# A change to a kernel

A Trainium2 kernel in Tile. Each change is traced through the code before it is run; then its result is given, and at the end why.

## The kernel

This version passes the check below. Parts that the changes do not touch are left out, as marked.

~~~python
from contextlib import ExitStack, contextmanager
from functools import partial
import numpy as np
import concourse.bass as bass
import concourse.tile as tile
from concourse import mybir
from concourse._compat import with_exitstack
from concourse.masks import make_identity
F32 = mybir.dt.float32
I32 = mybir.dt.int32
AF = mybir.ActivationFunctionType
ALU = mybir.AluOpType
AX = mybir.AxisListType
PSUM = bass.MemoryType.PSUM
P = 128
S = 512
D = 256
S2 = 64
NT = S // P
KC = D // P
# ... lines 21 to 26 left out
def _pipeline(units, stages, later=None, pieces=1):
    units = list(units)
# ... lines 29 to 33 left out
        for _ in range(pieces):
# ... lines 35 to 39 left out
def decoder_kernel(ctx: ExitStack, tc: tile.TileContext, a: dict, out: bass.AP):
    nc = tc.nc
    NB = a["x"].shape[0]
    NE = a["mo_w1"].shape[0]
# ... lines 44 to 48 left out
    pe, act, dve, pool, sp = nc.tensor, nc.scalar, nc.vector, nc.gpsimd, nc.sync
    const = ctx.enter_context(tc.tile_pool(name="const", bufs=1))
    ring = ctx.enter_context(tc.tile_pool(name="ring", bufs=8))
    work = ctx.enter_context(tc.tile_pool(name="work", bufs=2))
    pp = {}
    @contextmanager
    def psum(name, s, t, o):
        pool_of = partial(tc.tile_pool, space=PSUM, reuse_waits="tile")
# ... lines 57 to 63 left out
    def phase(name):
        return tc.tile_pool(name=name, bufs=2, side="right", reuse_waits="tile")
    def slot(name):
        return ring.tile([P, SLOT], F32, tag="slot", name=name)
    def s_tile(name):
        return pp["s"].tile([P, 2, 512], F32, tag="s", name=name)
    def t_tile(name):
        return pp["t"].tile([P, 4, P], F32, tag="t", name=name)
    def o_tile(name):
        return pp["o"].tile([P, 512], F32, tag="o", name=name)
    def u_tile(name):
        return t_tile(name).rearrange("p i n -> p (i n)") if pp["one"] else o_tile(name)
# ... lines 76 to 82 left out
    ident = const.tile([P, P], F32, name="ident")
# ... lines 84 to 86 left out
    one = const.tile([1, 1], F32, name="one")
# ... lines 88 to 97 left out
    xs = [const.tile([P, NT, D], F32, name=f"x{b}") for b in range(NB)]
    def load_x(b):
        sp.dma_start(out=xs[b], in_=a["x"][b].rearrange("(i p) d -> p i d", p=P))
    load_x(0)
    def rows(w):
        return w.rearrange("(c p) n -> p c n", p=P)
# ... lines 104 to 115 left out
    sp.dma_start(out=wkT, in_=rows(a["l0_wkT"]))
    sp.dma_start(out=wvT, in_=rows(a["l0_wvT"]))
    sp.dma_start(out=wdown, in_=rows(a["l0_wdown"]))
    sp.dma_start(out=wq0, in_=rows(a["l0_wq"]))
    sp.dma_start(out=wupk[0:64], in_=a["l0_wupk"])
    sp.dma_start(out=wupv[0:64], in_=a["l0_wupv"])
    sp.dma_start(out=fall, in_=a["decay"][0].partition_broadcast(P))
    sp.dma_start(out=rise, in_=a["decay"][S - 1].partition_broadcast(P))
# ... lines 124 to 126 left out
    sp.dma_start(out=decay, in_=a["decay"].rearrange("(i p) n -> p i n", p=P))
    sp.dma_start(out=wo0, in_=rows(a["l0_wo"]))
# ... lines 129 to 132 left out
    sp.dma_start(out=wup, in_=rows(a["ff_wexp"]))
    sp.dma_start(out=wdnT, in_=rows(a["ff_wconT"]))
    upb = const.tile([P, 8], F32, name="upb")
    sp.dma_start(out=upb, in_=a["ff_upb"].rearrange("(c p) -> p c", p=P))
    dnb = const.tile([P, D], F32, name="dnb")
    dnb2 = work.tile([P, D], F32, tag="r", name="dnb2", bufs=1)
    sp.dma_start(out=dnb, in_=a["ff_bcon"].partition_broadcast(P))
    sp.dma_start(out=dnb2, in_=a["ff_dbias"].partition_broadcast(P))
    bo1 = const.tile([P, D], F32, name="bo1")
    sp.dma_start(out=bo1, in_=a["xa_bo"].partition_broadcast(P))
    ctxT = const.tile([P, KC, NB * S2], F32, name="ctxT")
    sp.dma_start(out=ctxT, in_=rows(a["ctxT"]))
    small = const.tile([P, 16], F32, name="small")
    sp.dma_start(out=small, in_=a["small"])
    hmask, rev = small[:, 0:8], small[:, 8:16]
    def transposed(dst, src, width=D):
        for c in range(width // P):
            t = t_tile("tT")
# ... lines 151 to 153 left out
    def x_transposed(b):
        xT = work.tile([P, KC, S], F32, tag="xT", name="xT")
        transposed(xT, xs[b])
        return xT
    def norm_tiles():
        return [work.tile([P, NT, n], F32, tag=tag, name=tag) for tag, n in (("st", 6), ("mv", 2))]
# ... lines 160 to 173 left out
        def scaling(held=lambda instruction: instruction):
# ... lines 175 to 189 left out
    def r_tile():
        return work.tile([P, NT, D], F32, tag="r", name="r", bufs=1)
# ... lines 192 to 214 left out
        return ph.tile([P, 2, n], F32, tag="p", name="p", bufs=bufs)
    def pt_tile(bufs=2):
        return ph.tile([P, 2, NT, P], F32, tag="pt", name="pt", bufs=bufs)
    def col(name, n):
        return work.tile([P, n], F32, tag=name, name=name, bufs=4)
    def masked_softmax(s, p, m, n, scale, sums, at):
        nm = col("nm", 2)
        for j in range(2):
            dve.tensor_tensor_reduce(
# ... lines 224 to 226 left out
                scale=-scale,
# ... lines 228 to 232 left out
        for j in range(2):
            act.activation(
                p[:, j, 0:n], p[:, j, 0:n], AF.Exp,
                bias=nm[:, j : j + 1], scale=-1.0, accum_out=sums[:, at + j : at + j + 1],
# ... lines 237 to 243 left out
    def butterfly_ops(bfly, bias_row, ahead=4):
# ... lines 245 to 275 left out
        waiting, coefs, last = [], 0, None
        for fetch, run, mult in stages():
            waiting.append((fetch and fetch(), run, mult))
            coefs += fetch is not None
            while coefs == ahead:
                w, run, mult = waiting.pop(0)
                if w is not None:
                    last, coefs = w, coefs - 1
                run(*([last] if mult else []))
                yield
        for w, run, mult in waiting:
            last = w if w is not None else last
            run(*([last] if mult else []))
            yield
    live = {}
    def nothing(*_):
        pass
    def l0_prepare(b):
        def turn(c):
            if c == 0:
                live["xT", b] = work.tile([P, KC, S], F32, tag="xT", name="xT")
            t = t_tile("tT")
# ... lines 298 to 300 left out
        def latent():
            xT = live["xT", b]
            latT = work.tile([P, S], F32, tag="lat", name="lat")
# ... lines 304 to 321 left out
    def l0_bank(name):
        return t_tile(name).rearrange("p i n -> p (i n)")
# ... lines 324 to 327 left out
        act.activation(k, s, AF.Identity, bias=aug)
# ... lines 329 to 344 left out
    def l0_maxima(b, g, i):
        q, k = live["q", b, g], live["k", b, g]
        mx = live["mx", b, g]
# ... lines 348 to 352 left out
        def most(heads):
            for h in heads:
                dve.tensor_tensor_reduce(
# ... lines 356 to 358 left out
                    scale=1.0,
# ... lines 360 to 395 left out
        live[name, b, g] = t
    def l0_probs(b, g, kt):
        kr, kf, qf, qr = [live[name, b, g] for name in ("kr", "kf", "qf", "qr")]
        diag = live["diag", b, g]
        keys = slice(kt * P, (kt + 1) * P)
        s2 = [s_tile("s_st") for _ in range(2)]
        heads = [(s2[h // 2][:, h % 2, :], h, slice(32 * h, 32 * h + 32)) for h in range(4)]
        if kt > 0:
            for s, h, r in heads:
                pe.matmul(s[:, 0 : kt * P], lhsT=kf[r, keys], rhs=qr[r, 0 : kt * P], start=True, stop=True)
        if kt < NT - 1:
            for s, h, r in heads:
                pe.matmul(s[:, (kt + 1) * P : S], lhsT=kr[r, keys], rhs=qf[r, (kt + 1) * P : S], start=True, stop=True)
        for s, h, r in heads:
            pe.transpose(s[:, keys], diag[:, kt, h, :], ident)
        pts = []
        for s in s2:
            pt = ph.tile([P, 2, S], F32, tag="pt", name="pt", bufs=2)
            act.activation(pt, s, AF.Exp, scale=1.0 / 16.0)
            pts.append(pt)
        live["pt", b, g, kt] = pts
    def l0_values(b, g, kt):
        pts = live.pop(("pt", b, g, kt))
        if kt == 0:
            live["o", b, g] = o_tile("o_pv")
        v, o = vaug[b % 2], live["o", b, g]
        for h in range(4):
            n = (4 * g + h) * 17
            pe.matmul(
                o[32 * h : 32 * h + 32, :],
                lhsT=v[:, kt, n : n + 32],
                rhs=pts[h // 2][:, h % 2, :],
                start=(kt == 0),
                stop=(kt == NT - 1),
            )
        if kt == NT - 1:
            oT = ph.tile([P, S], F32, tag="oT", name="oT", bufs=1)
            act.copy(oT, live.pop(("o", b, g)))
# ... lines 434 to 436 left out
    def l0_finish(b, g):
        if g == 0:
            live["att", b] = work.tile([P, NT, D], F32, tag="att", name="att")
        oT, att = live.pop(("oT", b, g)), live["att", b]
        t = t_tile("tO")
        for i in range(NT):
            pe.transpose(t[:, i, :], oT[:, i * P : (i + 1) * P], ident)
        t = t.rearrange("p i (h n) -> p i h n", n=32)
        rsum = col("rsum", 16).rearrange("p (i h) -> p i h", i=NT)
        dve.reciprocal(rsum, t[:, :, :, 16])
        dve.tensor_tensor(
            att[:, :, g * 64 : (g + 1) * 64].rearrange("p i (h n) -> p i h n", h=4),
            t[:, :, :, 0:16],
            rsum.unsqueeze(3).to_broadcast([P, NT, 4, 16]),
            ALU.mult,
        )
    def l0_output(b):
        made = {}
        def turn(c):
            if c == 0:
                if b == NB - 1:
                    made["aT"] = work.tile([P, KC, S], F32, tag="xT", name="aT")
# ... lines 459 to 461 left out
            t = t_tile("tT")
            for i in range(NT):
                pe.transpose(t[:, i, :], live["att", b][:, i, c * P : (c + 1) * P], ident)
            act.copy(aT[:, c, :], t.rearrange("p i n -> p (i n)"))
        def product(i2):
# ... lines 467 to 469 left out
            o = t_tile("o_out").rearrange("p (j i) n -> p j (i n)", j=2)
# ... lines 471 to 476 left out
            dve.tensor_tensor(r[:, 2 * i2 : 2 * i2 + 2, :], o, xs[b][:, 2 * i2 : 2 * i2 + 2, :], ALU.add)
            if b == NB - 1:
                statistics(made["norm"], r, (2 * i2, 2 * i2 + 1))
                if i2 == 1:
                    normed(xs[b], r, on_act=True, then=ends, norm=made["norm"])
        def scaled_parts():
# ... lines 483 to 488 left out
            yield
            yield
            statistics(made["norm"], r, (2, 3))
            yield
            ve = work.tile([P, NT], F32, tag="ve", name="ve")
            rs = work.tile([P, NT], F32, tag="rs", name="rs")
            dve.tensor_scalar(ve, mv[:, :, 1], LN_EPS, None, ALU.add)
            pool.tensor_tensor(rs, ve, mhalf, ALU.pow)
            yield
            dve.scalar_tensor_tensor(ve, mv[:, :, 0], -1.0, rs, ALU.mult, ALU.mult)
            yield
            for i in range(NT):
# ... lines 501 to 506 stand in the diff
        pool.memset(mneg, 0.0)
        for n in range(2):
            pool.memset(vaug[n], 1.0)
        scored = slot("scored").rearrange("p (h n) -> p h n", h=4)
        diags = [slot(f"diag{i}").rearrange("p (i h n) -> p i h n", i=NT, h=4) for i in range(2)]
        bias_row = bfly.tile([1, 1024], F32, name="bias_row")
# ... lines 513 to 518 stand in the diff
        with tc.manual_schedule(engines=ALL):
            turn0, turn1, latent, values0, values1 = l0_prepare(0)
            turn0()
            turn1()
            dve.tensor_tensor(wkT, wkT, wvT, ALU.add)
            pool.memset(wlat[:, :, 64:P], 0.0)
            o = o_tile("o_wlat")
            for c in range(KC):
                for k in range(KC):
                    pe.matmul(
                        o[:, c * 64 : (c + 1) * 64],
                        lhsT=wkT[:, k, c * P : (c + 1) * P],
                        rhs=wdown[:, k, :],
                        start=(k == 0),
                        stop=(k == KC - 1),
                    )
            act.copy(wlat[:, :, 0:64], o[:, 0 : KC * 64].rearrange("p (c n) -> p c n", c=KC))
            latent()
            l0_project(*units[0])
            for name in ("kr", "kf"):
                l0_scaled(*units[0], name)
            for i, piece in enumerate((values0, partial(l0_project, *units[1]), values1, nothing)):
                whole(*units[0], i)
                piece()
            l0_query(*units[2])
            l0_most(*units[0])
# ... lines 545 to 551 stand in the diff
                    maxima = [(*units[1], i) for i in range(NT)] + maxima
                ahead = units[n + 3] if n + 3 < len(units) else None
                after = units[n + 1] if n + 1 < len(units) else None
                if g == 0:
                    before = l0_prepare(b + 1) if b + 1 < NB else [nothing] * 5
                turn0, turn1, latent, values0, values1 = before
                turned0, turned1, product0, product1, scaled_parts = output or [nothing] * 4 + [None]
                close = {kt: [] for kt in range(NT)}
                wide = {kt: [] for kt in range(NT)}
                shift_at = 1 if n else 2
                if after:
                    close[shift_at].append(partial(l0_shift, *after))
                if n:
                    close[2].append(partial(l0_finish, *units[n - 1]))
                if ahead:
                    wide[1].append(partial(l0_query, *ahead))
                    wide[2].append(partial(l0_key, *ahead))
                if n == 0:
                    wide[0].append(partial(l0_key, *units[2]))
                    close[0].append(turn0)
                    close[1].append(turn1)
                elif g == 0:
                    wide[0].append(turn0)
                    wide[3].append(turn1)
                elif g == 1:
                    close[0].append(turned0)
                    wide[0].append(latent)
                    wide[3].append(turned1)
                elif g == 2:
                    wide[0].append(product0)
                    wide[3].append(values0)
# ... lines 583 to 594 stand in the diff
                        l0_values(*units[n - 1], NT - 1)
                    for piece in close[kt]:
                        piece()
                    rest[0]()
                    if after and kt == shift_at - 1 and n:
                        l0_most(*after)
                    next(parts, None)
# ... lines 602 to 612 stand in the diff
                        l0_most(*after)
                    if kt == 2 and n and g == 0:
                        output = l0_output(b - 1)
                    if (g, kt) == (2, 0) and scaled_parts:
# ... lines 617 to 707 stand in the diff
            live["pt", b] = ph.tile([P, 8, S], F32, tag="pt", name="pt", bufs=1)
        pt = live["pt", b]
        for c in range(2):
# ... lines 711 to 717 stand in the diff
        for c in range(KC):
# ... lines 719 to 725 stand in the diff
                )
        oT = ph.tile([P, KC, S], F32, tag="oT", name="oT", bufs=1)
        for c in range(KC):
            act.copy(oT[:, c, :], s[:, c, :])
# ... lines 730 to 741 stand in the diff
        for i in range(NT):
            dve.reciprocal(
                rsum[:, i, :].rearrange("p (c r e) -> p c r e", c=KC, r=4),
                sums[:, i, :].rearrange("p (r c e) -> p c r e", c=KC, r=4),
            )
        rx = ph.tile([P, NT, D], F32, tag="rx", name="rx", bufs=1)
        for i2 in range(2):
            t = t_tile("tO")
            for j in range(2):
                i = 2 * i2 + j
                for c in range(KC):
                    pe.transpose(t[:, 2 * j + c, :], oT[:, c, i * P : (i + 1) * P], ident)
            two = slice(2 * i2, 2 * i2 + 2)
            dve.tensor_tensor(
                rx[:, two, :].rearrange("p i (h n) -> p (i h) n", n=16),
                t.rearrange("p i (h n) -> p (i h) n", n=16),
                rsum[:, two, :].rearrange("p i h -> p (i h)").unsqueeze(2).to_broadcast([P, 32, 16]),
                ALU.mult,
            )
            (pool if b else dve).tensor_tensor(rx[:, two, :], rx[:, two, :], xs[b][:, two, :], ALU.add)
        normed(xs[b], rx, on_act=True, then=backs)
    pieces, backs, ends, pluses = [], [], [], []
    def ffn(b):
        xT = turned_x(b, ph.tile([P, KC, S], F32, tag="xF", name="xF", bufs=1))
        made = {}
        def up(f):
            s = o_tile("s_h") if f % 2 else t_tile("s_h").rearrange("p i n -> p (i n)")
            for c in range(KC):
                pe.matmul(
                    s,
                    lhsT=wup[:, c, f * P : (f + 1) * P],
                    rhs=xT[:, c, :],
                    start=(c == 0),
                    stop=(c == KC - 1),
                )
            act.activation(gates[f], s, AF.Gelu, bias=upb[:, f : f + 1])
        def plus():
            made["xb"] = work.tile([P, NT, D], F32, tag="att", name="xb")
            pool.tensor_tensor(made["xb"], xs[b], dnb.unsqueeze(1).to_broadcast([P, NT, D]), ALU.add)
        def down(n):
            if n == 0:
                made["r"] = r_tile()
            xb, r = made["xb"], made["r"]
            i, half = n // 2, n % 2
            i2, j = i // 2, i % 2
            if j == 0 and half == 0:
                made["o"] = (t_tile("o_out").rearrange("p i n -> p (i n)") if i2 else o_tile("o_out")).rearrange(
                    "p (i n) -> p i n", i=2
                )
            for f in range(4 * half, 4 * half + 4):
                pe.matmul(
                    made["o"][:, j, :],
                    lhsT=gates[f][:, i * P : (i + 1) * P],
                    rhs=wdn[:, f, :],
                    start=(f == 0),
                    stop=(f == 7),
                )
            if j == 0 or half == 0:
                return
            two = slice(2 * i2, 2 * i2 + 2)
            dve.tensor_tensor(r[:, two, :], made["o"], xb[:, two, :], ALU.add)
            if i2 == 1:
                normed(xs[b], r, on_act=True, then=ends)
        pluses.append(plus)
# ... lines 806 to 820 stand in the diff
            for j in range(4):
                pe.transpose(t[:, j, :], wdnT[:, j % 2, (f + j // 2) * P : (f + j // 2 + 1) * P], ident)
            act.copy(wdn[:, f : f + 2, :].rearrange("p f n -> p (f n)"), t.rearrange("p j n -> p (j n)"))
        steps_ = [(b, i) for b in range(NB) for i in range(NT)]
        turn0, turn1, product0, product1, _ = unfinished
        def some(n):
            for _ in range(n):
                if pieces:
                    pieces.pop(0)()
# ... lines 830 to 865 stand in the diff
                l0x_back(b - 1)
            some(2)
            if i == 0:
                l0x_values(b - 1)
            if n < len(steps_):
# ... lines 871 to 890 stand in the diff
    def big_tile(name, bufs=1):
        return ph.tile([P, 8, S], F32, tag="big", name=name, bufs=bufs)
    dram = ctx.enter_context(tc.tile_pool(name="dram", bufs=1, space=bass.MemoryType.DRAM))
    rows_in = dram.tile([NE * REGION, ROW], F32, name="rows_in")
    total = dram.tile([NB * S + P, D], F32, name="total")
    keep = ctx.enter_context(tc.tile_pool(name="routing", bufs=1))
    inumbers = keep.tile([P, NB * NT + NE], I32, name="inumbers")
    numbers = keep.tile([P, NB * NT + NE], F32, name="numbers")
    tokens_at = keep.tile([P, NB * NT + 1], F32, name="tokens_at")
    pool.iota(inumbers[:, 0 : NB * NT + 1], pattern=[[P, NB * NT + 1]], base=0, channel_multiplier=1)
    dve.tensor_copy(tokens_at, inumbers[:, 0 : NB * NT + 1])
    zero = keep.tile([P, ROW], F32, name="zero")
# ... lines 903 to 905 left out
    for n in range(NE * REGION // (NT * P)):
        sp.dma_start(out=fills[n], in_=zero.unsqueeze(1).to_broadcast([P, NT, ROW]))
    def l1_turn(b, c):
        if c == 0:
            live["xT", b] = work.tile([P, KC, S], F32, tag="xT", name="xT")
        t = t_tile("tT")
        for i in range(NT):
            pe.transpose(t[:, i, :], xs[b][:, i, c * P : (c + 1) * P], ident)
        act.copy(live["xT", b][:, c, :], t.rearrange("p i n -> p (i n)"))
    def l1_latent(b):
        xT = live["xT", b]
        latT = work.tile([P, S], F32, tag="lat", name="lat")
        o = t_tile("o_lat").rearrange("p i n -> p (i n)")
        for k in range(KC):
            pe.matmul(o, lhsT=wkdT[:, k, :], rhs=xT[:, k, :], start=(k == 0), stop=(k == KC - 1))
        act.copy(latT, o)
        live["lat", b] = latT
    def l1_query(b, c):
        s = live["qk_of", b, c] = s_tile("s_q")
        for kc in range(KC):
            pe.matmul(
                s[:, 0, :],
                lhsT=wqT[:, kc, c * P : (c + 1) * P],
                rhs=live["xT", b][:, kc, :],
# ... lines 930 to 932 left out
    def l1_key(b, c):
        s = live["qk_of", b, c]
        pe.matmul(s[:, 1, :], lhsT=wkuT[:, c * P : (c + 1) * P], rhs=live["lat", b], start=True, stop=True)
    def l1_rope(b, c):
        s = live.pop(("qk_of", b, c))
        qk = ph.tile([P, 2, S], F32, tag="qk", name="qk")
        other = turned[:, c % 2]
        dve.tensor_tensor(other, s, cs[:, 1, :].unsqueeze(1).to_broadcast([P, 2, S]), ALU.mult)
        dve.tensor_tensor(qk, s, cs[:, 0, :].unsqueeze(1).to_broadcast([P, 2, S]), ALU.mult)
# ... lines 942 to 945 left out
    def l1_v(b, c):
        latT = live["lat", b]
        t = t_tile("t_v")
        for j in range(NT):
            pe.matmul(
                t[:, j, :], lhsT=latT[:, j * P : (j + 1) * P], rhs=wvuT[:, c * P : (c + 1) * P], start=True, stop=True
            )
        v = ph.tile([P, NT, P], F32, tag="vc", name="vc")
        act.copy(v, t)
        live["v", b, c] = v
    units = [(b, c) for b in range(NB) for c in range(8)]
# ... lines 957 to 959 left out
    def scaled(p, sums, n):
        rsum = col("rsum", 4)
        dve.reciprocal(rsum[:, 0:2], sums[:, 0:2])
# ... lines 963 to 966 left out
    def l1_scores(b, c):
        qk = live["qk", b, c]
        for m in range(3):
            if m == 0:
                ss = [t_tile("s_sc").rearrange("p i n -> p (i n)") for _ in range(2)]
            else:
                s = s_tile("s_sc")
                ss = [s[:, j, :] for j in range(2)]
            p = live["p", b, c, m] = ph.tile([P, 2, sum(i + 1 for i in GROUPS[m]) * P], F32, tag=f"p{m}", name="p")
            for i, at in zip(GROUPS[m], starts(m)):
                n = (i + 1) * P
                for j in range(2):
                    h = 64 * j
                    pe.matmul(
                        ss[j][:, at : at + n],
# ... lines 982 to 986 left out
                live["s", b, c, i] = [s[:, at : at + n] for s in ss], p[:, :, at : at + n], col("sums", 2), col("nm", 2)
        del live["qk", b, c]
    def l1_maxima(b, c, i):
        ss, p, _, nm = live["s", b, c, i]
        for j in range(2):
            dve.tensor_tensor_reduce(
# ... lines 993 to 995 left out
                scale=-1.0 / 8.0,
# ... lines 997 to 1001 left out
    def l1_exps(b, c, i, heads=(0, 1)):
        _, p, sums, nm = live["s", b, c, i]
# ... lines 1004 to 1007 left out
    def l1_scaling(b, c, i):
        _, p, sums, _ = live.pop(("s", b, c, i))
# ... lines 1010 to 1015 left out
    def l1_transposes(b, c, m):
        p = live.pop(("p", b, c, m))
        pt = pt_tile(bufs=3)
# ... lines 1019 to 1025 left out
    def l1_values(b, c):
        v = live.pop(("v", b, c))
        o = o_tile("o_pv")
        for m in BEHIND:
            pt = live.pop(("pt", b, c, m))
# ... lines 1031 to 1045 left out
    def l1_out(b):
# ... lines 1047 to 1057 left out
        def added(i2):
            two = slice(2 * i2, 2 * i2 + 2)
# ... lines 1060 to 1066 left out
        def scale(i2):
# ... lines 1068 to 1081 left out
    with phase("l1_self") as ph, tc.manual_schedule(engines=ALL):
# ... lines 1083 to 1089 left out
        output, kept = [], nothing
        for n in range(len(units) + 1):
# ... lines 1092 to 1143 left out
            if behind:
                kept = l1_values(*behind)
                if behind[1] == 7:
                    output = l1_out(behind[0])
# ... lines 1148 to 1163 left out
        sp.dma_start(out=dst, in_=rows(a[name]))
    NC2 = NB * S2
    HALF = (S + S2) // 2
# ... lines 1167 to 1179 left out
    def l1x_context_values(b):
# ... lines 1181 to 1183 left out
        both = work.tile([P, S], F32, tag="lat", name="both")
# ... lines 1185 to 1190 left out
    def l1x_share(b):
        live["xT", b] = work.tile([P, KC, S], F32, tag="xT", name="xT")
        for c in range(KC):
            t = t_tile("tT")
# ... lines 1195 to 1197 left out
    def l1x_project(b, c, what):
        xT = live["xT", b]
# ... lines 1200 to 1227 left out
    def l1x_scores(b, c, i):
        q, k = live["q", b, c], live["k", b, c]
        p = p_tile(S + S2, bufs=4)
        sums = col("sums", 4)
        nm = col("nm", 2)
        ss = [s_tile("s_sc")[:, :, 0:HALF] for _ in range(2)]
# ... lines 1234 to 1243 left out
    def l1x_exps(b, c, i):
        ss, p, sums, nm = live.pop(("s", b, c, i))
# ... lines 1246 to 1250 left out
    def l1x_scaling(b, c, i):
        p, sums = live["p", b, c, i]
        scaled(p, sums, S + S2)
    def l1x_transposes(b, c, i, meanwhile):
        p, _ = live.pop(("p", b, c, i))
        p = p.rearrange("p j n -> p (j n)")
        if i == 0:
            live["pt", b, c] = pts[c % 2], ph.tile([P, S], F32, tag="pt2", name="pt2")
        pt, pt2 = live["pt", b, c]
# ... lines 1260 to 1263 left out
        for j, copy in ((0, dve.tensor_copy), (1, act.copy)):
# ... lines 1265 to 1268 left out
    def l1x_values(b, c):
        o = o_tile("o_pv")
        pt, pt2 = live.pop(("pt", b, c))
# ... lines 1272 to 1283 left out
    def l1x_out(b):
# ... lines 1285 to 1295 left out
        def fresh():
            return work.tile([P, NT, 6], F32, tag="st", name="st"), work.tile([P, NT, 2], F32, tag="mv", name="mv")
        def scale(dst, src, norm, rs, two):
# ... lines 1299 to 1303 left out
        def product(i2):
# ... lines 1305 to 1312 left out
            two = slice(2 * i2, 2 * i2 + 2)
# ... lines 1314 to 1330 left out
    sp.dma_start(out=gb[:, 0, :], in_=a["mo_gamma"].rearrange("(c p) -> p c", p=P))
    sp.dma_start(out=gb[:, 1, :], in_=a["mo_beta"].rearrange("(c p) -> p c", p=P))
    rw = keep.tile([P, KC, NE], F32, name="rw")
    sp.dma_start(out=rw, in_=rows(a["mo_rwT"]))
# ... lines 1335 to 1349 left out
    def e_tile(name):
        return work.tile([P, NT, NE], F32, tag=name, name=name, bufs=1)
    def e_col(name):
        return work.tile([P, NT], F32, tag=name, name=name, bufs=1)
# ... lines 1354 to 1359 left out
        xnT = work.tile([P, KC, S], F32, tag="xT", name="xnT")
# ... lines 1361 to 1387 left out
        act.activation(pr, pr, AF.Exp, scale=1.0 / 1.5)
# ... lines 1389 to 1404 left out
        rest = e_tile("rest")
# ... lines 1406 to 1409 left out
        pr, (picks, rest) = live.pop(("pr", b)), live.pop(("picks", b))
        picks.append(greatest(e_tile("pick1"), rest))
        picked = work.tile([P, NT + 1, NE], F32, tag="both", name="both", bufs=1)
        pool.memset(picked[:, NT, :], 0.0)
        both, z = picked[:, 0:NT, :], live["z", b]
# ... lines 1415 to 1421 left out
        tiles = picked.rearrange("p i e -> p (i e)")
# ... lines 1423 to 1447 left out
        at = steps[:, 0 : ETILES : every]
# ... lines 1449 to 1488 left out
    tables_rows = ctx.enter_context(tc.tile_pool(name="rows", bufs=1))
# ... lines 1490 to 1505 left out
        tiles, pairs, cum, more = e_vec("tiles"), e_vec("pairs"), e_vec("cum2"), e_vec("more")
# ... lines 1507 to 1531 left out
        at, _, size = where[n]
# ... lines 1533 to 1539 left out
        sp.dma_start(out=xr, in_=by_tile[bass.ds(m, size)].rearrange("i p d -> p i d"))
        sp.dma_start(out=w1, in_=a["mo_w1"][bass.ds(e, 1)].rearrange("o (c p) n -> p (o c) n", p=P))
        sp.dma_start(out=w2, in_=a["mo_w2"][bass.ds(e, 1)].rearrange("o (f p) n -> p (o f) n", p=P))
# ... lines 1543 to 1561 left out
        _, w1, _, _ = live["load", n]
# ... lines 1563 to 1581 left out
        _, mine, size = where[n]
        h = live.pop(("h", n))
        xr, _, w2, cells = live.pop(("load", n))
# ... lines 1585 to 1619 left out
        steps_ = [(b, c, i) for b in range(NB) for c in range(4) for i in range(NT)]
        aside = {}
# ... lines 1622 to 1680 left out
    ph = ctx.enter_context(phase("l1_experts"))
# ... lines 1682 to 1690 left out
        sp.dma_start(out=halves[b], in_=total[b * S : (b + 1) * S, :].rearrange("(p i) d -> p i d", p=P))
# ... lines 1692 to 1704 left out
    rope = np.stack([np.tile(cos.T, (2, 1)), np.tile(sin.T, (2, 1))])
    p = np.arange(P)
    causal = np.zeros((P, S), f)
# ... lines 1708 to 1717 left out
    ctx = i["ctx_1024"].reshape(-1, D)
# ... lines 1719 to 1773 left out
~~~

## The check

Each version is built for the chip and then run in the instruction-level simulator with its race detector on. The run must end, and the outputs must be finite and agree with the reference within bounds. A version can fail by a data race, a semaphore race, a deadlock, NaN or inf, wrong values, a read of memory that it has not written, or a refusal by the build. The simulator fills memory that was never written with NaN and refuses most reads of bytes that still belong to an earlier tile. Tile gives a tile its slot at its first write; tiles of one tag take their slots in the order in which the code first writes them, while other ready work may be reordered; a deadlock over slots is found when the kernel is built.

## Change 1, to the kernel above

~~~diff
--- before.py
+++ after.py
@@ -501,6 +501,90 @@
                 act.activation(xs[b][:, i, :], r[:, i, :], AF.Identity, bias=ve[:, i : i + 1], scale=rs[:, i : i + 1])
                 yield
         return [partial(turn, 0), partial(turn, 1), partial(product, 0), partial(product, 1), scaled_parts]
+    def turn_piece(b, c):
+        if c == 0:
+            live["xT", b] = work.tile([P, KC, S], F32, tag="xT", name="xT")
+        t = t_tile("tT")
+        for i in range(NT):
+            pe.transpose(t[:, i, :], xs[b][:, i, c * P : (c + 1) * P], ident)
+        act.copy(live["xT", b][:, c, :], t.rearrange("p i n -> p (i n)"))
+    def turned_x(b, xT=None):
+        if xT is None:
+            xT = work.tile([P, KC, S], F32, tag="xT", name="xT")
+        for c in range(KC):
+            t = t_tile("tT")
+            for i in range(NT):
+                pe.transpose(t[:, i, :], xs[b][:, i, c * P : (c + 1) * P], ident)
+            act.copy(xT[:, c, :], t.rearrange("p i n -> p (i n)"))
+        return xT
+    def l0x_mask(b):
+        bias = early.tile([P, NT, S2], F32, tag="bias", name="bias")
+        sp.dma_start(out=bias.bitcast(I32), in_=a["mask"][b].rearrange("(i p) k -> p i k", p=P))
+        live["bias", b] = bias
+    def l0x_bias(b):
+        bias = live["bias", b]
+        dve.tensor_scalar(bias, bias.bitcast(I32), 1.0, 4.0e9, ALU.subtract, ALU.mult)
+    def l0x_spread(b, c, bd):
+        pool.tensor_tensor(
+            bd,
+            ctxT[:, c, b * S2 : (b + 1) * S2].unsqueeze(1).to_broadcast([P, 8, S2]),
+            hmask.unsqueeze(2).to_broadcast([P, 8, S2]),
+            ALU.mult,
+        )
+        live["bd", b, c] = bd
+    def l0x_keys(b):
+        bd = ph.tile([P, KC, 8, S2], F32, tag="bd", name="bd")
+        for c in range(KC):
+            l0x_spread(b, c, bd[:, c])
+        l0x_mask(b)
+        l0x_bias(b)
+    def l0x_scores(b, i, p=None, by=None):
+        xT, bias = live["xT", b], live["bias", b]
+        ss = [s_tile("s_xs") for _ in range(2)]
+        for c in range(KC):
+            for r in range(4):
+                quarter = slice(32 * r, 32 * r + 32)
+                pe.matmul(
+                    ss[r // 2][:, r % 2, c * P : (c + 1) * P],
+                    lhsT=xT[quarter, c, i * P : (i + 1) * P],
+                    rhs=live["bd", b, c][quarter, 2 * r : 2 * r + 2].rearrange("p h k -> p (h k)"),
+                    start=True,
+                    stop=True,
+                )
+        if p is None:
+            p = ph.tile([P, 16, S2], F32, tag="p", name="p", bufs=4)
+        mx = col("mx16", 16)
+        live["p", b, i] = p
+        def add(j):
+            dve.tensor_tensor(
+                p[:, 8 * j : 8 * j + 8].rearrange("p (r h) k -> p r h k", r=2),
+                ss[j][:, :, 0 : 2 * P].rearrange("p r (h k) -> p r h k", k=S2),
+                bias[:, i, :].unsqueeze(1).unsqueeze(1).to_broadcast([P, 2, 4, S2]),
+                ALU.add,
+            )
+        def less():
+            dve.tensor_reduce(mx, p, AX.X, ALU.max)
+            (by or pool).tensor_tensor(p, p, mx.unsqueeze(2).to_broadcast([P, 16, S2]), ALU.subtract)
+        if by is None:
+            add(0)
+            add(1)
+            less()
+            return None
+        return [partial(add, 0), lambda: (add(1), less())]
+    def l0x_exps(b, i):
+        act.activation(live["p", b, i], live["p", b, i], AF.Exp, scale=0.25)
+    def l0x_sums(b, i):
+        if i == 0:
+            live["sums", b] = early.tile([P, NT, 16], F32, tag="sums16", name="sums")
+        dve.tensor_reduce(live["sums", b][:, i, :], live["p", b, i], AX.X, ALU.add)
+    def l0x_context(b):
+        for j in range(2):
+            sp.dma_start(
+                out=live["v2"][64 * j : 64 * (j + 1), b % 2, :, 16 * j : 16 * (j + 1)],
+                in_=a["ctx"][b * S2 : (b + 1) * S2, :].rearrange("k (h two n) -> k h two n", two=2, n=16)[:, :, j, :],
+            )
+    opened = ExitStack()
+    early = opened.enter_context(tc.tile_pool(name="early", bufs=2))
     with tc.tile_pool(name="bfly", bufs=1, side="right") as bfly, phase("l0_self") as ph, psum("a", 3, 1, 1):
         vaug = [ph.tile([P, NT, 288], F32, name=f"vaug{n}", bufs=1) for n in range(2)]
         mneg = ph.tile([P, NT, P], F32, name="mneg", bufs=1)
@@ -513,6 +597,11 @@
         sp.dma_start(out=bias_row, in_=a["ff_bexp"].rearrange("(o n) -> o n", o=1))
         butterfly = butterfly_ops(bfly, bias_row)
         units = [(b, g) for b in range(NB) for g in range(4)]
+        def bias_sum():
+            o = l0_bank("o_bias")
+            for f in range(8):
+                pe.matmul(o[:, f : f + 1], lhsT=bias_row[0:1, f * P : (f + 1) * P], rhs=one, start=True, stop=True)
+            dve.tensor_tensor(upb, o[:, 0:8], upb, ALU.add)
         def whole(b, g, i):
             for part in l0_maxima(b, g, i):
                 part()
@@ -545,7 +634,7 @@
             l0_shift(*units[0])
             for name in ("qf", "qr"):
                 l0_scaled(*units[0], name)
-            output, parts = None, iter(())
+            output, parts, waiting = None, iter(()), []
             for n, (b, g) in enumerate(units):
                 maxima = [(*units[n + 2], i) for i in range(NT)] if n + 2 < len(units) else []
                 if n == 0:
@@ -583,12 +672,22 @@
                 else:
                     wide[0].append(product1)
                     wide[3].append(values1)
+                cb = n + 2 - len(units)
+                if cb == -1:
+                    wide[1].append(partial(turn_piece, 0, 0))
+                    wide[2].append(partial(turn_piece, 0, 1))
+                elif cb == 0:
+                    wide[1].append(partial(turn_piece, 1, 0))
+                    wide[2].append(partial(turn_piece, 1, 1))
+                elif cb == 1:
+                    wide[1].append(bias_sum)
                 scalings = {0: ("kr",), 1: ("kf",), 2: ("qf", "qr"), 3: ()} if n else {0: ("kr",), 1: ("kf",), 2: (), 3: ("qf", "qr")}
                 for kt in range(NT):
                     rest = l0_maxima(*maxima.pop(0)) if maxima else [nothing, nothing]
-                    last = n + 2 >= len(units)
-                    if last:
-                        l0_probs(b, g, kt)
+                    if cb >= 0:
+                        if kt % 2 == 0:
+                            both = slot("px").rearrange("p (i h k) -> p i h k", i=2, k=S2)
+                        rest = l0x_scores(cb, kt, both[:, kt % 2], dve if cb == 0 else pool)
                     if kt:
                         l0_values(b, g, kt - 1)
                     elif n:
@@ -602,11 +701,36 @@
                     if after:
                         for name in scalings[kt]:
                             l0_scaled(*after, name)
-                    if not last:
-                        l0_probs(b, g, kt)
+                    if waiting:
+                        l0x_exps(*waiting.pop())
+                    l0_probs(b, g, kt)
                     for piece in wide[kt]:
                         piece()
                     rest[1]()
+                    if cb == -2 and kt == 2:
+                        l0x_mask(0)
+                    elif cb == -1 and kt == 0:
+                        bd = vaug[0].rearrange("p i n -> p (i n)")[:, 0 : KC * S].rearrange("p (c h k) -> p c h k", c=KC, k=S2)
+                        l0x_spread(0, 0, bd[:, 0])
+                        l0x_bias(0)
+                        l0x_mask(1)
+                    elif cb == -1 and kt == 1:
+                        l0x_spread(0, 1, bd[:, 1])
+                        live["v2"] = work.tile([P, 2, 8, 32], F32, tag="lat", name="v2")
+                        pool.memset(live["v2"], 0.0)
+                        l0x_context(0)
+                        l0x_context(1)
+                    elif cb == 0:
+                        if kt < KC:
+                            tag = ("q", "k")[kt]
+                            bd = ph.tile([P, S], F32, tag=tag, name="bd", bufs=(3, 2)[kt])
+                            l0x_spread(1, kt, bd.rearrange("p (h k) -> p h k", k=S2))
+                        if kt == 0:
+                            l0x_bias(1)
+                    if cb == 1:
+                        l0x_sums(0, kt)
+                    if cb >= 0:
+                        waiting.append((cb, kt))
                     if n == 0:
                         whole(*maxima.pop(0))
                     if after and kt == shift_at - 1 and not n:
@@ -617,91 +741,18 @@
                         parts = scaled_parts()
                     for _ in range((3, 4, 1, 2)[kt]):
                         next(butterfly, None)
+                    if cb == -1 and kt == NT - 1:
+                        for _ in butterfly:
+                            pass
                 if n == 0:
                     pool.tensor_tensor(dnb, dnb, dnb2, ALU.add)
             l0_values(*units[-1], NT - 1)
             l0_finish(*units[-1])
             for _ in parts:
                 pass
+            l0x_exps(*waiting.pop())
             unfinished = l0_output(NB - 1)
-            for _ in butterfly:
-                pass
-        o = o_tile("o_bias")
-        for f in range(8):
-            pe.matmul(o[:, f : f + 1], lhsT=bias_row[0:1, f * P : (f + 1) * P], rhs=one, start=True, stop=True)
-        dve.tensor_tensor(upb, o[:, 0:8], upb, ALU.add)
     ctx.enter_context(psum("b", 2, 3, 1))
-    wqT = slot("wqT").rearrange("p (c n) -> p c n", c=KC)
-    kd_ku = slot("kd_ku")
-    wkdT = kd_ku[:, 0:256].rearrange("p (c n) -> p c n", c=KC)
-    wkuT = kd_ku[:, 256:1280]
-    wvuT = slot("vu")[:, 0:1024]
-    tabs = slot("tabs")
-    cs = tabs[:, 0:1024].rearrange("p (t n) -> p t n", t=2)
-    causal = tabs[:, 1024:1536]
-    def weights_of_layer_1():
-        sp.dma_start(out=wqT, in_=rows(a["at_wqT"]))
-        sp.dma_start(out=wkdT, in_=rows(a["at_wkdT"]))
-        sp.dma_start(out=wkuT, in_=a["at_wkuT"])
-        sp.dma_start(out=wvuT, in_=a["at_wvuT"])
-        sp.dma_start(out=cs[:, 0, :], in_=a["rope"][0])
-        for h in range(0, P, 32):
-            sp.dma_start(out=cs[h : h + 32, 1, :], in_=a["rope"][1][h ^ 32 : (h ^ 32) + 32, :])
-        sp.dma_start(out=causal, in_=a["causal"])
-    def turned_x(b, xT=None):
-        if xT is None:
-            xT = work.tile([P, KC, S], F32, tag="xT", name="xT")
-        for c in range(KC):
-            t = t_tile("tT")
-            for i in range(NT):
-                pe.transpose(t[:, i, :], xs[b][:, i, c * P : (c + 1) * P], ident)
-            act.copy(xT[:, c, :], t.rearrange("p i n -> p (i n)"))
-        return xT
-    def l0x_keys(b):
-        bd = ph.tile([P, KC, 8, S2], F32, tag="bd", name="bd")
-        for c in range(KC):
-            pool.tensor_tensor(
-                bd[:, c],
-                ctxT[:, c, b * S2 : (b + 1) * S2].unsqueeze(1).to_broadcast([P, 8, S2]),
-                hmask.unsqueeze(2).to_broadcast([P, 8, S2]),
-                ALU.mult,
-            )
-        mi = ph.tile([P, NT, S2], I32, tag="mi", name="mi")
-        sp.dma_start(out=mi, in_=a["mask"][b].rearrange("(i p) k -> p i k", p=P))
-        bias = ph.tile([P, NT, S2], F32, tag="bias", name="bias")
-        dve.tensor_scalar(bias, mi, 1.0, 4.0e9, ALU.subtract, ALU.mult)
-        live["bd", b], live["bias", b] = bd, bias
-    def l0x_scores(b, i):
-        xT, bd, bias = live["xT", b], live["bd", b], live["bias", b]
-        if i == 0:
-            live["sums", b] = ph.tile([P, NT, 16], F32, tag="sums", name="sums")
-        ss = [s_tile("s_xs") for _ in range(2)]
-        for c in range(KC):
-            for r in range(4):
-                quarter = slice(32 * r, 32 * r + 32)
-                pe.matmul(
-                    ss[r // 2][:, r % 2, c * P : (c + 1) * P],
-                    lhsT=xT[quarter, c, i * P : (i + 1) * P],
-                    rhs=bd[quarter, c, 2 * r : 2 * r + 2].rearrange("p h k -> p (h k)"),
-                    start=True,
-                    stop=True,
-                )
-        p = ph.tile([P, 16, S2], F32, tag="p", name="p", bufs=4)
-        mx = col("mx16", 16)
-        for j, s in enumerate(ss):
-            dve.tensor_tensor(
-                p[:, 8 * j : 8 * j + 8].rearrange("p (r h) k -> p r h k", r=2),
-                s[:, :, 0 : 2 * P].rearrange("p r (h k) -> p r h k", k=S2),
-                bias[:, i, :].unsqueeze(1).unsqueeze(1).to_broadcast([P, 2, 4, S2]),
-                ALU.add,
-            )
-        dve.tensor_reduce(mx, p, AX.X, ALU.max)
-        pool.tensor_tensor(p, p, mx.unsqueeze(2).to_broadcast([P, 16, S2]), ALU.subtract)
-        live["p", b, i] = p
-    def l0x_exps(b, i):
-        act.activation(live["p", b, i], live["p", b, i], AF.Exp, scale=0.25)
-    def l0x_sums(b, i):
-        dve.tensor_reduce(live["sums", b][:, i, :], live["p", b, i], AX.X, ALU.add)
     def l0x_transposes(b, i):
         pf = live.pop(("p", b, i)).rearrange("p h k -> p (h k)")
         if i == 0:
@@ -711,7 +762,7 @@
             t = t_tile("tP")
             for h in range(4):
                 pe.transpose(t[:, h, :], pf[:, (4 * c + h) * P : (4 * c + h + 1) * P], ident)
-            act.copy(pt[:, 4 * c : 4 * c + 4, i * P : (i + 1) * P], t)
+            (dve.tensor_copy if b == 0 and c else act.copy)(pt[:, 4 * c : 4 * c + 4, i * P : (i + 1) * P], t)
     def l0x_values(b):
         pt = live.pop(("pt", b))
         s = s_tile("s_xpv")
@@ -719,7 +770,7 @@
             for r in range(4):
                 pe.matmul(
                     s[32 * r : 32 * r + 32, c, :],
-                    lhsT=v2[b % 2][:, 4 * c + r, :],
+                    lhsT=live["v2"][:, b % 2, 4 * c + r, :],
                     rhs=pt[:, 2 * r + c, :],
                     start=True,
                     stop=True,
@@ -730,12 +781,6 @@
         live["oT", b] = oT
         if b + 2 < NB:
             l0x_context(b + 2)
-    def l0x_context(b):
-        for j in range(2):
-            sp.dma_start(
-                out=v2[b % 2][64 * j : 64 * (j + 1), :, 16 * j : 16 * (j + 1)],
-                in_=a["ctx"][b * S2 : (b + 1) * S2, :].rearrange("k (h two n) -> k h two n", two=2, n=16)[:, :, j, :],
-            )
     def l0x_back(b):
         oT, sums = live.pop(("oT", b)), live.pop(("sums", b))
         rsum = ph.tile([P, NT, 16], F32, tag="rsum16", name="rsum16")
@@ -806,15 +851,6 @@
         pieces.extend(partial(up, f) for f in range(8))
         pieces.extend(partial(down, n) for n in range(2 * NT))
     with phase("l0_context_ffn") as ph, tc.manual_schedule(engines=ALL):
-        v2 = [ph.tile([P, 8, 32], F32, name=f"v2{n}", bufs=1) for n in range(2)]
-        for n in range(2):
-            pool.memset(v2[n], 0.0)
-            l0x_context(n)
-        l0x_keys(0)
-        live["xT", 0] = turned_x(0)
-        more = [slot(f"gate{n}") for n in range(2)]
-        gates = [more[f // 4][:, f % 4 * S : (f % 4 + 1) * S] for f in range(8)]
-        weights_of_layer_1()
         wdn = ph.tile([P, 8, D], F32, tag="wdn", name="wdn", bufs=1)
         def wdn_piece(f):
             t = t_tile("tW")
@@ -830,36 +866,55 @@
         def run(queue):
             if queue:
                 queue.pop(0)()
-        for n, aside in enumerate((None, turn0, turn1, product0)):
-            l0x_scores(*steps_[n])
-            if aside is not None:
-                aside()
-            l0x_exps(*steps_[n])
-        for n in range(NT):
-            l0x_sums(*steps_[n])
+        for n, aside in enumerate((nothing, turn0, turn1, nothing)):
             l0x_transposes(*steps_[n])
-        l0x_keys(1)
-        live["xT", 1] = turned_x(1)
+            aside()
+        product0()
         l0x_values(0)
-        for f in range(0, 8, 2):
-            wdn_piece(f)
-        l0x_scores(*steps_[NT])
+        product1()
         l0x_back(0)
-        product1()
-        l0x_exps(*steps_[NT])
+        l0x_sums(1, 0)
+        l0x_transposes(1, 0)
+        for n in range(1, NT - 1):
+            for f in range(4 * n - 4, 4 * n, 2):
+                wdn_piece(f)
+            l0x_sums(1, n)
+            l0x_transposes(1, n)
+        l0x_keys(2)
+        live["xT", 2] = turned_x(2)
         run(backs)
-        ffn(0)
-        run(pluses)
-        for n in range(NT + 1, len(steps_) + 3):
+        more = [slot(f"gate{n}") for n in range(2)]
+        gates = [more[f // 4][:, f % 4 * S : (f % 4 + 1) * S] for f in range(8)]
+        for n in range(2 * NT, len(steps_) + 3):
             b, i = n // NT, n % NT
-            early = b == 1 or n == 2 * NT
-            if i == 2 and b > 1:
+            if n == 3 * NT:
+                wqT = slot("wqT").rearrange("p (c n) -> p c n", c=KC)
+                kd_ku = slot("kd_ku")
+                wkdT = kd_ku[:, 0:256].rearrange("p (c n) -> p c n", c=KC)
+                wkuT = kd_ku[:, 256:1280]
+                wvuT = slot("vu")[:, 0:1024]
+                tabs = slot("tabs")
+                cs = tabs[:, 0:1024].rearrange("p (t n) -> p t n", t=2)
+                causal = tabs[:, 1024:1536]
+                sp.dma_start(out=wqT, in_=rows(a["at_wqT"]))
+                sp.dma_start(out=wkdT, in_=rows(a["at_wkdT"]))
+                sp.dma_start(out=wkuT, in_=a["at_wkuT"])
+                sp.dma_start(out=wvuT, in_=a["at_wvuT"])
+                sp.dma_start(out=cs[:, 0, :], in_=a["rope"][0])
+                for h in range(0, P, 32):
+                    sp.dma_start(out=cs[h : h + 32, 1, :], in_=a["rope"][1][h ^ 32 : (h ^ 32) + 32, :])
+                sp.dma_start(out=causal, in_=a["causal"])
+            first = n == 2 * NT
+            if i == 2:
                 run(backs)
             if n < len(steps_):
                 l0x_scores(b, i)
             if n <= len(steps_):
                 l0x_sums(*steps_[n - 1])
                 l0x_transposes(*steps_[n - 1])
+            if first:
+                ffn(0)
+                run(pluses)
             if i == 1:
                 run(ends)
             if i == 1 and b > 1:
@@ -871,20 +926,22 @@
                 l0x_exps(b, i)
             if i == 2 and b + 1 < NB:
                 live["xT", b + 1] = turned_x(b + 1)
-            some(1 if early else 2)
+            some(2)
             if i == 0 and b + 1 < NB:
-                l0x_keys(b + 1)
-            elif i == 1 and b == 1:
                 l0x_keys(b + 1)
             if i == 3:
                 run(pluses)
             if i == 2 and b > 1:
                 ffn(b - 1)
-        run(pluses)
-        run(ends)
+        since = 0
         while pieces:
             run(pieces)
+            since = since + 1 if ends else 0
+            if since == 3:
+                run(ends)
+                run(pluses)
         run(ends)
+    opened.close()
     turned = slot("turned").rearrange("p (two j n) -> p two j n", two=2, j=2)
     woT1 = slot("woT1").rearrange("p (c n) -> p c n", c=8)
     sp.dma_start(out=woT1, in_=rows(a["at_woT"]))
~~~

### Trace

1. Hunks in order.
 - 501: adds `turn_piece` and the moved `turned_x`. `l0x_mask` writes tag `bias` through `bitcast(I32)`, and `l0x_bias` reads it through `bitcast(I32)` and writes it as F32. `l0x_spread` and `l0x_scores` now use per-c `bd` and split adds. Sums go to `sums16` in the new left pool `early` (bufs=2).
 - 513: `bias_sum` on the single t bank.
 - 545: list `waiting`.
 - 583: `cb`, wide pieces, `slot("px")` (four ring tiles), context scores as `rest`.
 - 602: pending exps, one place for `l0_probs`, `bd` in `vaug[0]` and tags `q`/`k`, `v2` in tag `lat`.
 - 617: butterfly drained at cb -1; layer-1 slots moved.
 - 711 to 730: copy engine, `v2` index.
 - 806 to 871: start order, gates, loop from 2*NT, tail with `since`.

2. Batches. The value of NB is not printed. `l0x_keys(2)`, `turned_x(2)` and `n == 3 * NT` need more than two batches, and the parity of `vaug` and `xs[1]` needs an even number, at least four. With NB=4, units=16: cb=-2 at n=12, -1 at n=13, 0 at n=14, 1 at n=15, all with b=3.

3. Does `bd` in `vaug[0]` overwrite live values? Batch 3 reads `vaug[1]`. Batch 2's last `l0_values` runs at n=12, kt=0. `l0x_spread(0, 0, ...)` is at n=13. At b=3 `before` is `[nothing] * 5`, so no later values piece writes it. The view takes 1024 of 4*288=1152 floats. It closes.

4. Tags `q` and `k` for batch 1. `l0_query` and `l0_key` for unit 15 are issued at n=12. With three q buffers the first `bd` takes unit 13's slot, whose `qf`/`qr` were made at n=12. With two k buffers the second takes unit 14's, whose `kr`/`kf` were made at n=13. The original `bufs` values stand in omitted lines. The only readers are `l0x_scores(1, ...)` at n=15, after both writes at n=14.

5. Inputs of the scores. `turn_piece(0, c)` at n=13 reads `xs[0]`, finished batches earlier. `turn_piece(1, c)` at n=14 reads `xs[1]`, whose `scaled_parts` began at b=2, g=2. The xT tag (work, two buffers) runs xT2, xT3, new xT0, new xT1, then `aT`, then `turned_x(2)`. `aT` needs xT0, last read at n=14; `turned_x(2)` needs xT1, last read at n=15. Both are earlier in the code. The mask DMA at n=12 and `l0x_bias(0)` at n=13 precede the first add at n=14; bias 1 is converted at n=14 and read at n=15.

6. PSUM in scope "a": s has three two-bank buffers. Each kt writes X0, X1 (context), then P0, P1 (probs). X0 needs the previous X1, freed by `add(1)` in `rest[1]()`. X1 and P0 need the previous P0 and P1, freed by Exp activations. P1 needs this X0, freed by `add(0)`, which `rest[0]()` issues before `l0_probs`. Do the engine queues close a cycle? ACT's `l0x_exps(*waiting.pop())` waits for `less` of the previous kt, already issued on DVE or Pool, so no queue holds its own predecessor. Each score bank sees one quarter r only, so row tiles do not meet within a bank; the PSUM page of the Trainium skill makes that a collision.

7. Pending exps: (0,0) is pushed at n=14, kt=0 and popped at kt=1; (0,3) is popped at n=15, kt=0, before `l0x_sums(0, 0)`; (1,3) is popped after the loop. Every p gets one Exp. Its sum comes after: (0,kt) at n=15, (1,0) to (1,2) in the new prologue, (1,3) at n=8 of the next loop.

8. Ring of eight. px0 and px1 are first written at n=14 and px2, px3 at n=15. 2*16*64=2048 floats fits a slot, as diag (4*4*128) does. Live then are `wup`, `wdnT`, the diags, and whichever of the attention weights occupy slots. Does px0's first write, its first add on DVE, find a free slot? If every slot were held by a tile whose last reader waits behind that add, that would be a cycle found at build. The slot calls for the weights are omitted, so the printed count (wup, wdnT, two diags as likely holders) leaves four for px0 and others. At n=15 `scored`, diag0 and tiles used only for unit 15's preparation are finished. This rests on unseen lines.

9. Ring afterwards. The px tiles are last read by `l0x_transposes(1, 3)` at n=8. gate0 is written first at `up(0)`, gate1 at `up(4)`, and wqT, kd_ku, vu, tabs at n=12. wup plus two gates plus four is seven, so they fit. wqT's first reader is layer 1.

10. `v2` in tag `lat`: 2*8*32=512 floats matches latT. It takes batch 2's latent slot at n=13. Pool memset, then the four context DMAs, write one tile, so tile dependencies order them. `l0x_context(b + 2)` rewrites half `b % 2` only after `l0x_values(b)`. Layer 1's second latent waits for its release.

11. Butterfly: drained at n=13, kt=3. `bias_sum` at n=15 reads `bias_row` after it, still inside `bfly`. Eight matmuls with start=True write disjoint columns and none accumulates later. `upb` is read by Gelu in the next phase.

12. Prologue of the next phase. `pt` has one buffer: `l0x_values(0)` precedes `l0x_transposes(1, 0)`. The wdn pieces run for f=0,2 (n=1) and 4,6 (n=2), all four. `l0x_back(0)` appends to `backs`, and `run(backs)` precedes `ffn(0)` at n=8. Sums 2 (n=9) needs sums 0, released by back(0); sums 3 (n=13) needs sums 1, released by back(1) at n=9.

13. Does ffn(1) overwrite `xF` (one buffer) while `up` pieces of ffn(0) wait? Counting only the diff's `some(2)` gives up(0) to up(5) by n=10, which would deadlock. The printed body has another `some(2)` after `l0x_back`, so each trip runs four: up 0-3 at n=8, 4-7 at n=9. ffn(1) comes at n=10, so the count corrects the suspicion.

14. `down(0)` at n=10 needs the single r tile. Batch 3's normalisation is held in `ends` and run at n=9, before it. That also finishes `xs[3]` before `turned_x(3)` at n=10. ffn(0)'s `down` ends at n=11; its `ends` run at n=13, before ffn(1)'s `down(0)` at n=14.

15. xb uses tag att, two buffers. plus0 at n=8, plus1 at n=11, plus2 at n=15 (xb0 was last read at n=11). ffn(2)'s `down` 0-3 is at n=18, then ffn(3). In the tail, down 4-7 fill `ends`; two pieces later `since == 3` runs `ends` and plus3, whose slot xb1 was last read at n=15. ffn(3)'s `down(0)` comes six pieces later, with xb and r ready. The last `ends` runs after the loop.

16. Pools and names. `early` is the pool; the old boolean of that name is gone, and `first` is new. `opened.close()` follows the right-side phase and precedes the `dram` and `keep` pools; of the pools entered meanwhile, only the PSUM pools of scope "b" are still open. `early` adds 2*(1024+256)=2560 bytes per partition to the l0_self stage, whose total cannot be formed. New Pool operands (`bd`, `v2`, p) are all in SBUF; the new DVE copy reads PSUM and writes SBUF.

17. Weighing. No printed line gives a certain fault. The riskiest access is px0's first write at n=14: its slot depends on omitted ring holders. The closest counted hazard, `xF`, is closed by the second `some(2)`. The forecast is a pass, with a slot deadlock at build as the main alternative.

Verdict before the run: it passes the check (chance of passing: 76 in 100).

### Result

The version passed the check.

## Why change 1 passed

A near version deadlocked:

~~~text
DeadlockException: Deadlock detected!
Tile r_9362 (needed by I-9380, InstTensorTensor from kernel.py::847) is waiting for a slot of tag 'r' (without tag= or offset=, a tile's tag is its name) of pool 'work' (bufs=1); all of that tag's slots are held by r_9264.
Tile o_pv_9729 (needed by I-9730, InstMatmult from kernel.py::1090) is waiting for a slot of tag 'o' of pool 'ps_ob' (bufs=1); all of that tag's slots are held by o_out_9363.
Tile q1_k1_18294 (needed by I-18299, InstDMACopy from kernel.py::1219) is waiting for a slot of tag 'slot' of pool 'ring' (bufs=8); all of that tag's slots are held by kd_ku_7686, tabs_7688, turned_9421, v1_k2_18295, v2_o_18296, vu_7687, woT1_9422, wqT_7685.
[cut]
~~~

From that version to this one:

~~~diff
--- before.py
+++ after.py
@@ -934,9 +934,11 @@
             if i == 2 and b > 1:
                 ffn(b - 1)
-        some(2)
-        run(ends)
-        run(pluses)
+        since = 0
         while pieces:
             run(pieces)
+            since = since + 1 if ends else 0
+            if since == 3:
+                run(ends)
+                run(pluses)
         run(ends)
     opened.close()
~~~

With `NB` batches, the loop's last trip runs `down` 0 to 3 of batch `NB - 2`, then queues `ffn(NB - 1)`. Batch `NB - 2`'s `down` 4 to 7 and all 16 pieces of batch `NB - 1` are left for the tail. Tag `r` has one buffer (`bufs=1`). Batch `NB - 2`'s r is freed only after the normalisation that `normed(xs[b], r, on_act=True, then=ends)` leaves in `ends`. Batch `NB - 1`'s `made["r"] = r_tile()` needs that slot.

The near version ran `some(2)`, which is `down` 4 and 5. Its `run(ends)` then found nothing, because of the pieces left for the tail only a `down(7)` fills the list, and batch `NB - 2`'s had not run. The loop went on through batch `NB - 1`, and the next `run(ends)` stood after it. The add in batch `NB - 1`'s `down` therefore waited for r while the release lay later in the fixed order. The message reports this: `r_9362`, needed by an `InstTensorTensor`, waits on the only slot, held by `r_9264`. That these are batch `NB - 1`'s and batch `NB - 2`'s tiles is likely, not named. `o_pv_9729`, held up by `o_out_9363`, and the ring wait look like followers.

Here `since` reaches 3 after `down(7)`, `up(0)` and `up(1)`; `run(ends)` and `run(pluses)` then precede `down(0)`. The rule comes from code and message: under `manual_schedule`, when the releasing reads run on the engine that first writes the next tile, or wait for later work on that engine, they must be emitted before the next tile of a one-buffer tag needs the slot.

On a chip. No chip run of this version is shown, and a pass in the simulator leaves that open.

The trace in hindsight. The forecast was right. Steps 14 and 15, on step 2's four batches, decided it: they follow r through the `ends` of batches 3 and 0 (batch 1's, filled at n=15 and run at n=17, is not mentioned) and place the tail's `run(ends)` before batch 3's `down(0)`, which is what the near version lacked. Step 15 is false in one count: "`down(0)` comes six pieces later"; after `up(1)`, `up(2)` to `up(7)` are six pieces, and `down(0)` is the seventh. The weighing named `xF` as the closest counted hazard and px0's ring slot as the main alternative, while the near failure was on r. Step 8 guessed the ring holders from left-out lines; the pass settles that no slot cycle arises there. Step 2 assumed four batches, and step 4 rested on left-out `bufs` values. Step 16 left the space total open; the build settles that it fits.

To carry over. When deferred pieces are drained after a pipelined loop under a manual schedule, list the queue as it stands at loop exit. Check that each callback releasing a one-buffer tile is emitted after the piece that queues it and before the next user of that tag.
